# A change to a kernel

A Trainium2 kernel in Tile for eight cores. Each change is traced through the code before it is run; then its result is given, and at the end why.

## The inputs

From the reference program:

~~~python
kernel_name = 'mk_seq_preln_d1_jaxref_r2_9c740d'
~~~

The reference program's inputs, by name, type and shape, before any split over the cores:

~~~text
L0_attn_x: bfloat16 [8, 1024, 512]
L0_attn_W_DQ: bfloat16 [512, 128]
L0_attn_W_UQ: bfloat16 [128, 512]
L0_attn_W_QR: bfloat16 [128, 256]
L0_attn_W_DKV: bfloat16 [512, 128]
L0_attn_W_UK: bfloat16 [128, 512]
L0_attn_W_UV: bfloat16 [128, 512]
L0_attn_W_KR: bfloat16 [512, 16]
L0_attn_W_O: bfloat16 [512, 512]
L0_ffn_w_gate: bfloat16 [1408, 512]
L0_ffn_w_up: bfloat16 [1408, 512]
L0_ffn_w_down: bfloat16 [512, 1408]
~~~

## The kernel

This version passes the check below.

~~~python
import ml_dtypes
import numpy as np
from concourse import mybir
BF = mybir.dt.bfloat16
F32 = mybir.dt.float32
U16 = mybir.dt.uint16
U32 = mybir.dt.uint32
ALU = mybir.AluOpType
ACTF = mybir.ActivationFunctionType
AX = mybir.AxisListType
CORES = ("core_a", "core_b", "hbm")
S, D, H, DH, DR = 1024, 512, 16, 32, 16
SCALE = 1.0 / float(np.sqrt(np.float32(48.0)))
C80 = 80.0 * SCALE
def input_shard_spec():
    return {
        "L0_attn_x": (CORES, None, None),
        "L0_ffn_w_gate": ("hbm", ("core_a", "core_b")),
        "L0_ffn_w_up": ("hbm", ("core_a", "core_b")),
        "L0_ffn_w_down": (CORES, None),
    }
def _tables():
    inv = 10000.0 ** (-np.arange(0, DR, 2, dtype=np.float32) / DR)
    ang = np.arange(S, dtype=np.float32)[None, :] * inv[:, None]
    cos = np.repeat(np.cos(ang), 2, axis=0).astype(np.float32)
    sin = np.repeat(np.sin(ang), 2, axis=0).astype(np.float32)
    cs = np.concatenate([cos, sin], 0)
    tq = np.concatenate([np.ones((32, S), np.float32), cs] * 2, 0)
    selk = np.zeros((32, 128), np.float32)
    for d in range(16):
        for o in (32, 48, 96, 112):
            selk[d, o + d] = 1.0
            selk[16 + d, o + d] = 1.0
    ident = np.eye(128, dtype=np.float32)
    onehot = np.zeros((4, 128, 32), np.float32)
    sel = np.zeros((4, 128, 128), np.float32)
    for g in range(4):
        onehot[g, :, g] = 1.0
        if g == 0:
            onehot[g, :, 4:] = 1.0
        for r in range(4):
            sel[g, 32 * r + g, 32 * r:32 * r + 32] = 1.0
    bfc = np.zeros((128, 128 + 128 + 128 + 512), np.float32)
    bfc[:, 0:128] = ident
    bfc[:, 128:256] = np.tile(selk, (4, 1))
    bfc[:, 256:384] = onehot.transpose(1, 0, 2).reshape(128, 128)
    bfc[:, 384:896] = sel.transpose(1, 0, 2).reshape(128, 512)
    return tq, np.tile(cs, (4, 1)), bfc.astype(ml_dtypes.bfloat16)
def kernel(tc, ins, outs):
    nc = tc.nc
    out = outs[0]
    V, SC, G, PE = nc.vector, nc.scalar, nc.gpsimd, nc.tensor
    tq_np, cs_np, bfc_np = _tables()
    tq_d = nc.inline_tensor(tq_np)
    cs_d = nc.inline_tensor(cs_np)
    bfc_d = nc.inline_tensor(bfc_np)
    import contextlib
    with contextlib.ExitStack() as st:
        pool = lambda name, bufs: st.enter_context(tc.sbuf_pool(name=name, bufs=bufs))
        pp = lambda name, bufs: st.enter_context(tc.psum_pool(name=name, bufs=bufs))
        cst = pool("cst", 1)
        lnp = pool("lnp", 2)
        ppool = pool("pp", 4)
        fp = pool("fp", 2)
        ob_p = pool("ob", 2)
        ps_s = pp("ps_s", 2)
        ps_o = pp("ps_o", 1)
        ps_u = pp("ps_u", 1)
        ps_a = pp("ps_a", 1)
        ps_b = pp("ps_b", 1)
        wq1_cm = tc.sbuf_pool(name="wq1", bufs=1)
        wq1 = wq1_cm.__enter__()
        xt = cst.tile([128, 8, 512], BF, name="xt")
        xv = ins["L0_attn_x"][:, :, :].rearrange("o (t p) d -> p (o t) d", p=128)
        nc.sync.dma_start(out=xt[:, 0:2, :], in_=xv[:, 0:2, :])
        wdq = cst.tile([128, 4, 128], BF, name="wdq")
        wdkv = cst.tile([128, 4, 128], BF, name="wdkv")
        wkr0 = cst.tile([128, 4, 16], BF, name="wkr0")
        wuq0 = cst.tile([128, 512], BF, name="wuq0")
        wqr0 = cst.tile([128, 256], BF, name="wqr0")
        wuk0 = cst.tile([128, 512], BF, name="wuk0")
        wuv = cst.tile([128, 512], BF, name="wuv")
        wo = cst.tile([128, 4, 512], BF, name="wo")
        tq = cst.tile([128, S], F32, name="tq")
        cst32 = cst.tile([128, S], F32, name="cst32")
        bfc = cst.tile([128, 896], BF, name="bfc")
        kview = lambda n: ins[n][:, :].rearrange("(c p) m -> p c m", p=128)
        nc.scalar.dma_start(out=bfc[:], in_=bfc_d[:, :])
        nc.scalar.dma_start(out=wdq[:], in_=kview("L0_attn_W_DQ"))
        nc.scalar.dma_start(out=wdkv[:], in_=kview("L0_attn_W_DKV"))
        nc.gpsimd.dma_start(out=wkr0[:], in_=kview("L0_attn_W_KR"))
        nc.sync.dma_start(out=wuq0[:], in_=ins["L0_attn_W_UQ"][:, :])
        nc.sync.dma_start(out=wqr0[:], in_=ins["L0_attn_W_QR"][:, :])
        nc.sync.dma_start(out=wuk0[:], in_=ins["L0_attn_W_UK"][:, :])
        nc.sync.dma_start(out=wuv[:], in_=ins["L0_attn_W_UV"][:, :])
        nc.scalar.dma_start(out=cst32[:], in_=cs_d[:, :])
        nc.sync.dma_start(out=tq[:], in_=tq_d[:, :])
        wn = wq1.tile([128, 2112], BF, name="wn")
        gv = lambda n: ins[n][:, :].rearrange("(i p) k -> p i k", p=64)
        wn_g = wn[:, 0:1408].rearrange("p (i k) -> p i k", k=128)
        nc.sync.dma_start(out=wn_g[0:64], in_=gv("L0_ffn_w_gate"))
        nc.sync.dma_start(out=wn_g[64:128], in_=gv("L0_ffn_w_up"))
        nc.sync.dma_start(out=wn[0:64, 1408:2112], in_=ins["L0_ffn_w_down"][:, 0:704])
        nc.sync.dma_start(out=wn[64:128, 1408:2112], in_=ins["L0_ffn_w_down"][:, 704:1408])
        for c in range(1, 4):
            nc.sync.dma_start(out=xt[:, 2 * c:2 * c + 2, :], in_=xv[:, 2 * c:2 * c + 2, :])
        nc.sync.dma_start(out=wo[:], in_=kview("L0_attn_W_O"))
        ident = bfc[:, 0:128]
        selk = bfc[:, 128:256]
        onehot = lambda g: bfc[:, 256 + 32 * g:288 + 32 * g]
        sel = lambda g: bfc[:, 384 + 128 * g:512 + 128 * g]
        mhalf = cst.tile([128, 2], F32, name="mhalf")
        V.memset(mhalf[:], -0.5)
        wkr = cst.tile([128, 4, 32], BF, name="wkr")
        wqp = cst.tile([128, 16, 64], BF, name="wqp")
        wkp = cst.tile([128, 16, 64], BF, name="wkp")
        def swap_pairs(dst, src):
            d = dst.rearrange("p h (i t) -> p h i t", t=2)
            s = src.rearrange("p h (i t) -> p h i t", t=2)
            G.tensor_scalar_mul(out=d[:, :, :, 0], in0=s[:, :, :, 1], scalar1=-1.0)
            G.tensor_copy(out=d[:, :, :, 1], in_=s[:, :, :, 0])
        G.tensor_copy(out=wkr[:, :, 0:16], in_=wkr0[:])
        swap_pairs(wkr[:, :, 16:32], wkr0[:])
        G.tensor_copy(out=wqp[:, :, 0:32], in_=wuq0[:].rearrange("p (h d) -> p h d", d=32))
        qr0 = wqr0[:].rearrange("p (h d) -> p h d", d=16)
        G.tensor_copy(out=wqp[:, :, 32:48], in_=qr0)
        swap_pairs(wqp[:, :, 48:64], qr0)
        G.memset(wkp[:], 0.0)
        G.tensor_copy(out=wkp[:, :, 0:32], in_=wuk0[:].rearrange("p (h d) -> p h d", d=32))
        kT = cst.tile([128, 8, S], BF, name="kT")
        vS = cst.tile([128, 8, 512], BF, name="vS")
        qTs, x2s = [], []
        mine = wq1.tile([128, 2112], BF, name="mine")
        allw = cst.tile([128, 8, 2112], BF, name="allw")
        def ln_stats(src, tag):
            mv = lnp.tile([128, 2, 2], F32, name="mv" + tag)
            for t in range(2):
                stt = lnp.tile([128, 6], F32, name="st" + tag)
                V.bn_stats(out=stt[:], in_=src(t))
                V.bn_aggr(out=mv[:, t, :], in_=stt[:])
            ve = lnp.tile([128, 2], F32, name="ve" + tag)
            V.tensor_scalar_add(out=ve[:], in0=mv[:, :, 1], scalar1=1e-5)
            rs = lnp.tile([128, 2], F32, name="rs" + tag)
            G.tensor_tensor(out=rs[:], in0=ve[:], in1=mhalf[:], op=ALU.pow)
            return mv, rs
        def project(ci):
            c0 = 256 * ci
            mv, rs = ln_stats(lambda t: xt[:, 2 * ci + t, :], "1")
            xn = lnp.tile([128, 2, 512], BF, name="xn")
            xnT = lnp.tile([128, 4, 256], BF, name="xnT")
            pt = ps_a.tile([128, 4, 256], BF, name="pt", tag="a")
            for t in range(2):
                V.tensor_scalar(out=xn[:, t, :], in0=xt[:, 2 * ci + t, :], scalar1=mv[:, t, 0:1],
                                scalar2=rs[:, t:t + 1], op0=ALU.subtract, op1=ALU.mult)
                for c in range(4):
                    PE.transpose(pt[:, c, 128 * t:128 * t + 128], xn[:, t, 128 * c:128 * c + 128], ident)
            SC.copy(out=xnT[:], in_=pt[:])
            pc = ps_b.tile([128, 512], F32, name="pc", tag="b")
            for c in range(4):
                PE.matmul(pc[:, 0:256], wdq[:, c, :], xnT[:, c, :], start=(c == 0), stop=(c == 3))
            for c in range(4):
                PE.matmul(pc[:, 256:512], wdkv[:, c, :], xnT[:, c, :], start=(c == 0), stop=(c == 3))
            cT = lnp.tile([128, 512], BF, name="cT")
            SC.copy(out=cT[:], in_=pc[:])
            pk = ps_a.tile([128, 256], F32, name="pk", tag="a")
            for c in range(4):
                PE.matmul(pk[32 * c:32 * c + 32, :], wkr[:, c, :], xnT[:, c, :], start=True, stop=True)
            krp = lnp.tile([128, 256], BF, name="krp")
            V.tensor_tensor(out=krp[:], in0=pk[:], in1=cst32[:, c0:c0 + 256], op=ALU.mult)
            qT = lnp.tile([128, 8, 256], BF, name="qT")
            for pr in range(0, 8, 2):
                pq = ps_b.tile([128, 2, 256], F32, name="pq", tag="b")
                for z in range(2):
                    PE.matmul(pq[:, z, :], wqp[:, 2 * (pr + z):2 * (pr + z) + 2, :], cT[:, 0:256], start=True, stop=True)
                V.tensor_tensor(out=qT[:, pr:pr + 2, :], in0=pq[:],
                                in1=tq[:, c0:c0 + 256].unsqueeze(1).to_broadcast([128, 2, 256]), op=ALU.mult)
                pkk = ps_a.tile([128, 2, 256], F32, name="pkk", tag="a")
                for z in range(2):
                    PE.matmul(pkk[:, z, :], wkp[:, 2 * (pr + z):2 * (pr + z) + 2, :], cT[:, 256:512], start=True, stop=False)
                    PE.matmul(pkk[:, z, :], selk, krp[:], start=False, stop=True)
                SC.copy(out=kT[:, pr:pr + 2, c0:c0 + 256], in_=pkk[:])
            for t in range(2):
                pv = ps_b.tile([128, 512], F32, name="pv", tag="b")
                PE.matmul(pv[:], cT[:, 256 + 128 * t:384 + 128 * t], wuv[:], start=True, stop=True)
                SC.copy(out=vS[:, 2 * ci + t, :], in_=pv[:])
            qTs.append(qT)
        def attention(ci):
            qT = qTs[ci]
            psum_u = ps_u.tile([128, 256], F32, name="sums")
            osb = lnp.tile([128, 4, 256], BF, name="osb")
            oT = lnp.tile([128, 4, 256], BF, name="oT")
            for g in range(4):
                po = ps_o.tile([128, 256], F32, name="po")
                for u in range(ci + 1):
                    diag = u == ci
                    w = 384 if diag else 512
                    for pr in (2 * g, 2 * g + 1):
                        sp = ps_s.tile([128, 2, 512], F32, name="sp")
                        for jj in range(2):
                            j = 2 * u + jj
                            q0 = 128 if (diag and jj == 1) else 0
                            for a in range(2):
                                PE.matmul(sp[:, a, 256 * jj:256 * jj + 256 - q0],
                                          kT[64 * a:64 * a + 64, pr, 128 * j:128 * j + 128],
                                          qT[64 * a:64 * a + 64, pr, q0:256], start=True, stop=True)
                        pb = ppool.tile([128, 2, 512], BF, name="pb")
                        SC.activation(out=pb[:, :, 0:w], in_=sp[:, :, 0:w], func=ACTF.Exp, scale=SCALE)
                        if diag:
                            blk = pb[:, :, :].rearrange("p a (b q) -> p a b q", b=2)[:, :, :, 0:128]
                            G.affine_select(out=blk, in_=blk, pattern=[[0, 2], [0, 2], [1, 128]], base=0,
                                            channel_multiplier=-1, compare_op=ALU.is_ge, fill=0.0)
                        for jj in range(2):
                            j = 2 * u + jj
                            q0 = 128 if (diag and jj == 1) else 0
                            for a in range(2):
                                h = 2 * pr + a
                                r = h % 4
                                rhs = pb[:, a, 256 * jj:256 * jj + 256 - q0]
                                PE.matmul(po[32 * r:32 * r + 32, q0:256], vS[:, j, 32 * h:32 * h + 32], rhs,
                                          start=(j == 0), stop=(j == 2 * ci + 1), skip_group_check=True)
                                PE.matmul(psum_u[32 * r:32 * r + 32, q0:256], onehot(g), rhs,
                                          start=(j == 0 and g == 0), stop=(j == 2 * ci + 1 and g == 3), skip_group_check=True)
                SC.copy(out=osb[:, g, :], in_=po[:])
            rec = lnp.tile([128, 256], BF, name="rec")
            with nc.allow_low_precision(reason="softmax normaliser in bf16"):
                V.reciprocal(out=rec[:], in_=psum_u[:])
            for g in range(4):
                pbc = ps_a.tile([128, 256], F32, name="pbc", tag="a")
                PE.matmul(pbc[:], sel(g), rec[:], start=True, stop=True)
                V.tensor_tensor(out=oT[:, g, :], in0=pbc[:], in1=osb[:, g, :], op=ALU.mult)
            x2 = lnp.tile([128, 2, 512], F32, name="x2")
            for t in range(2):
                pw = ps_b.tile([128, 512], F32, name="pw", tag="b")
                for g in range(4):
                    PE.matmul(pw[:], oT[:, g, 128 * t:128 * t + 128], wo[:, g, :], start=(g == 0), stop=(g == 3))
                V.tensor_tensor(out=x2[:, t, :], in0=pw[:], in1=xt[:, 2 * ci + t, :], op=ALU.add)
            x2s.append(x2)
        def prep_weights():
            wq = wq1.tile([128, 2112], BF, name="wq")
            wscs = []
            for (f0, f1) in ((0, 1408), (1408, 2112)):
                n = f1 - f0
                nb = n // 16
                am = wq1.tile([128, nb], F32, name=f"wam{f0}")
                V.tensor_reduce(out=am[:], in_=wn[:, f0:f1].rearrange("p (b e) -> p b e", e=16), op=ALU.max, axis=AX.X,
                                apply_absolute_value=True)
                sc = wq1.tile([128, nb], F32, name=f"wsc{f0}")
                V.tensor_scalar(out=sc[:], in0=am[:], scalar1=1.0 / 6.0, scalar2=1e-12, op0=ALU.mult, op1=ALU.max)
                ri = wq1.tile([128, nb], F32, name=f"wri{f0}")
                V.reciprocal(out=ri[:], in_=sc[:])
                V.tensor_scalar_mul(out=ri[:], in0=ri[:], scalar1=1.0 - 2.0 ** -21)
                vt = wq1.tile([128, 1408], F32, name="wv")
                mt = wq1.tile([128, 1408], F32, name="wm")
                v, m = vt[:, 0:n], mt[:, 0:n]
                e16 = lambda t: t.rearrange("p (b e) -> p b e", e=16)
                V.tensor_tensor(out=e16(v), in0=e16(wn[:, f0:f1]), in1=ri[:].unsqueeze(2).to_broadcast([128, nb, 16]), op=ALU.mult)
                V.tensor_scalar(out=m.bitcast(U32), in0=v.bitcast(U32), scalar1=0x7F800000, scalar2=0x00400000,
                                op0=ALU.bitwise_and, op1=ALU.bitwise_or)
                V.tensor_scalar(out=m, in0=m, scalar1=1.5, scalar2=float(2 ** 22), op0=ALU.max, op1=ALU.mult)
                V.tensor_tensor(out=v, in0=v, in1=m, op=ALU.add)
                V.tensor_tensor(out=v, in0=v, in1=m, op=ALU.subtract)
                if f0 == 0:
                    V.tensor_tensor(out=wq[:, 0:1408].rearrange("p (i e b) -> p i b e", e=16, b=8),
                                    in0=v.rearrange("p (i b e) -> p i b e", e=16, b=8),
                                    in1=sc[:].rearrange("p (i b) -> p i b", b=8).unsqueeze(3).to_broadcast([128, 11, 8, 16]),
                                    op=ALU.mult)
                else:
                    V.tensor_tensor(out=wq[:, 1408:2112].rearrange("p (e b) -> p b e", e=16), in0=e16(v),
                                    in1=sc[:].unsqueeze(2).to_broadcast([128, 44, 16]), op=ALU.mult)
            for (i0, i1) in ((0, 6), (6, 11)):
                n = i1 - i0
                pw = ps_a.tile([128, 6, 128], BF, name="pwt", tag="a")
                for i in range(i0, i1):
                    PE.transpose(pw[:, i - i0, :], wq[:, 128 * i:128 * i + 128], ident)
                for gu in range(2):
                    src = pw[:, 0:n, 64 * gu:64 * gu + 64].rearrange("p i (b e) -> p i b e", e=16)
                    dst = mine[:, 704 * gu:704 * gu + 704].rearrange("p (e i b) -> p i b e", e=16, b=4)[:, i0:i1]
                    V.tensor_copy(out=dst, in_=src)
            wd = wq[:, 1408:2112]
            lo, hi = ident[0:64, 0:64], ident[64:128, 64:128]
            p0 = ps_a.tile([128, 6, 64], BF, name="pd0", tag="a")
            p1 = ps_b.tile([128, 6, 64], BF, name="pd1", tag="b")
            for q in range(5):
                PE.transpose(p0[:, q, :], wd[0:64, 128 * q:128 * q + 128], lo)
            PE.transpose(p0[0:64, 5, :], wd[0:64, 640:704], lo)
            for q in range(5):
                PE.transpose(p1[:, 1 + q, :], wd[64:128, 64 + 128 * q:192 + 128 * q], hi)
            PE.transpose(p1[64:128, 0, :], wd[64:128, 0:64], hi)
            md = mine[:, 1408:2112].rearrange("p (q m) -> p q m", m=64)
            V.tensor_copy(out=md[:, 0:5, :], in_=p0[:, 0:5, :])
            V.tensor_copy(out=md[0:64, 5, :], in_=p0[0:64, 5, :])
            V.tensor_copy(out=md[:, 6:11, :], in_=p1[:, 1:6, :])
            V.tensor_copy(out=md[64:128, 5, :], in_=p1[64:128, 0, :])
            with tc.collective(replica_groups=[list(range(8))], shared_outs=[allw[:]], sems=1) as cc:
                (rv,) = cc.sems
                cc.remote_dma_broadcast_einops(allw[:], mine[:], remote_sem=rv, repeat="R p f -> S p R f")
                cc.wait_inc(rv, 16, acquire=[allw[:]])
        def quant(h, o, b, tag, dst, mul):
            n = o * 16 * b
            hv = h.rearrange("p (o e b) -> p o e b", e=16, b=b)
            am = fp.tile([128, o, b], F32, name="am" + tag)
            V.tensor_reduce(out=am[:], in_=hv.rearrange("p o e b -> p o b e"), op=ALU.max, axis=AX.X,
                            apply_absolute_value=True)
            V.tensor_scalar(out=am[:], in0=am[:], scalar1=1.0 / 6.0, scalar2=1e-12 / mul, op0=ALU.mult, op1=ALU.max)
            sc = fp.tile([128, o, b], BF, name="sc" + tag)
            ri = fp.tile([128, o, b], BF, name="ri" + tag)
            V.tensor_scalar_mul(out=sc[:], in0=am[:], scalar1=mul)
            with nc.allow_low_precision(reason="block scale in bf16"):
                V.reciprocal(out=ri[:], in_=am[:])
            bc = lambda t: t.unsqueeze(2).to_broadcast([128, o, 16, b])
            q4 = lambda t: t.rearrange("p (o e b) -> p o e b", e=16, b=b)
            v = fp.tile([128, n], BF, name="v" + tag)
            m = fp.tile([128, n], BF, name="m" + tag)
            V.tensor_tensor(out=q4(v[:]), in0=hv, in1=bc(ri[:]), op=ALU.mult)
            V.tensor_scalar(out=m[:].bitcast(U16), in0=v[:].bitcast(U16), scalar1=0x7F80, scalar2=0x0040,
                            op0=ALU.bitwise_and, op1=ALU.bitwise_or)
            V.tensor_scalar(out=m[:], in0=m[:], scalar1=1.5, scalar2=64.0, op0=ALU.max, op1=ALU.mult)
            V.tensor_tensor(out=v[:], in0=v[:], in1=m[:], op=ALU.add)
            V.tensor_tensor(out=v[:], in0=v[:], in1=m[:], op=ALU.subtract)
            G.tensor_tensor(out=q4(dst), in0=q4(v[:]), in1=bc(sc[:]), op=ALU.mult)
        def ffn(ci):
            x2 = x2s[ci]
            mv, rs = ln_stats(lambda t: x2[:, t, :], "2")
            ob = ob_p.tile([128, 2, 512], BF, name="ob")
            for t in range(2):
                xn = fp.tile([128, 512], BF, name="xn2")
                V.tensor_scalar(out=xn[:].rearrange("p (c e b) -> p c b e", e=16, b=8),
                                in0=x2[:, t, :].rearrange("p (c b e) -> p c b e", e=16, b=8),
                                scalar1=mv[:, t, 0:1], scalar2=rs[:, t:t + 1], op0=ALU.subtract, op1=ALU.mult)
                xq = fp.tile([128, 512], BF, name="xq")
                quant(xn[:], 4, 8, "x", xq[:], 1.0)
                pt = ps_a.tile([128, 4, 128], BF, name="ptx", tag="a")
                for c in range(4):
                    PE.transpose(pt[:, c, :], xq[:, 128 * c:128 * c + 128], ident)
                xqT = fp.tile([128, 4, 128], BF, name="xqT")
                SC.copy(out=xqT[:], in_=pt[:])
                h = fp.tile([128, 1408], BF, name="h")
                for cc in range(4):
                    hf, o = cc // 2, 352 * (cc % 2)
                    pg = ps_a.tile([128, 352], F32, name="pg", tag="a")
                    pu = ps_b.tile([128, 352], F32, name="pu", tag="b")
                    for c in range(4):
                        PE.matmul(pg[:], xqT[:, c, :], allw[:, 2 * c + hf, o:o + 352], start=(c == 0), stop=(c == 3))
                    for c in range(4):
                        PE.matmul(pu[:], xqT[:, c, :], allw[:, 2 * c + hf, 704 + o:704 + o + 352], start=(c == 0), stop=(c == 3))
                    th = fp.tile([128, 352], BF, name="th")
                    SC.activation(out=th[:], in_=pg[:], func=ACTF.Tanh, scale=0.5)
                    us = fp.tile([128, 352], BF, name="us")
                    SC.copy(out=us[:], in_=pu[:])
                    V.scalar_tensor_tensor(out=th[:], in0=th[:], scalar=1.0, in1=pg[:], op0=ALU.add, op1=ALU.mult)
                    G.tensor_tensor(out=h[:, 352 * cc:352 * cc + 352], in0=th[:], in1=us[:], op=ALU.mult)
                hq = fp.tile([128, 1408], BF, name="hq")
                quant(h[:], 2, 44, "h", hq[:], 0.5)
                hT = fp.tile([128, 11, 128], BF, name="hT")
                for (q0, q1, ps, tg) in ((0, 6, ps_a, "a"), (6, 11, ps_b, "b")):
                    ph = ps.tile([128, 6, 128], BF, name="ph" + tg, tag=tg)
                    for q in range(q0, q1):
                        PE.transpose(ph[:, q - q0, :], hq[:, 128 * q:128 * q + 128], ident)
                    SC.copy(out=hT[:, q0:q1, :], in_=ph[:, 0:q1 - q0, :])
                pdn = ps_b.tile([128, 8, 64], F32, name="pdn", tag="b")
                for q in range(11):
                    PE.matmul(pdn[:], hT[:, q, :], allw[:, :, 1408 + 64 * q:1472 + 64 * q], start=(q == 0), stop=(q == 10))
                V.tensor_tensor(out=ob[:, t, :], in0=pdn[:].rearrange("p r m -> p (r m)"), in1=x2[:, t, :], op=ALU.add)
            ev = ev_p.tile([128, 8, 1024], BF, name="ev")
            with tc.collective(replica_groups=[list(range(8))], shared_outs=[ev[:]], sems=1) as cc:
                (rv,) = cc.sems
                cc.remote_dma_broadcast_einops(ev[:], ob[:].rearrange("p t d -> p (t d)"), remote_sem=rv, repeat="R p f -> S p R f")
                cc.wait_inc(rv, 16, acquire=[ev[:]])
            for t in range(2):
                r0 = 256 * ci + 128 * t
                nc.sync.dma_start(out=out[:, r0:r0 + 128, :].rearrange("r p d -> p r d"), in_=ev[:, :, 512 * t:512 * t + 512])
        project(0)
        prep_weights()
        wq1_cm.__exit__(None, None, None)
        ev_p = st.enter_context(tc.sbuf_pool(name="evp", bufs=1, reuse_waits="tile"))
        project(1)
        attention(0)
        project(2)
        attention(1)
        ffn(0)
        project(3)
        attention(2)
        ffn(1)
        attention(3)
        ffn(2)
        ffn(3)
~~~

## The check

Each version is built for the chip and then run in the instruction-level simulator with its race detector on. The run must end, and the outputs must be finite and agree with the reference within bounds. A version can fail by a data race, a semaphore race, a deadlock, NaN or inf, wrong values, a read of memory that it has not written, or a refusal by the build. The simulator fills memory that was never written with NaN and refuses most reads of bytes that still belong to an earlier tile. Tile gives a tile its slot at its first write; tiles of one tag take their slots in the order in which the code first writes them, while other ready work may be reordered; a deadlock over slots is found when the kernel is built.

## Change 1, to the kernel above

~~~diff
--- before.py
+++ after.py
@@ -62,6 +62,8 @@
         lnp = pool("lnp", 2)
         ppool = pool("pp", 4)
         fp = pool("fp", 2)
+        fp4 = pool("fp4", 4)
+        fp3 = pool("fp3", 3)
         ob_p = pool("ob", 2)
         ps_s = pp("ps_s", 2)
         ps_o = pp("ps_o", 1)
@@ -145,100 +147,132 @@
             return mv, rs
         def project(ci):
             c0 = 256 * ci
-            mv, rs = ln_stats(lambda t: xt[:, 2 * ci + t, :], "1")
-            xn = lnp.tile([128, 2, 512], BF, name="xn")
-            xnT = lnp.tile([128, 4, 256], BF, name="xnT")
-            pt = ps_a.tile([128, 4, 256], BF, name="pt", tag="a")
-            for t in range(2):
-                V.tensor_scalar(out=xn[:, t, :], in0=xt[:, 2 * ci + t, :], scalar1=mv[:, t, 0:1],
-                                scalar2=rs[:, t:t + 1], op0=ALU.subtract, op1=ALU.mult)
+            L = {}
+            def p_ln():
+                mv, rs = ln_stats(lambda t: xt[:, 2 * ci + t, :], "1")
+                xn = lnp.tile([128, 2, 512], BF, name="xn")
+                for t in range(2):
+                    V.tensor_scalar(out=xn[:, t, :], in0=xt[:, 2 * ci + t, :], scalar1=mv[:, t, 0:1],
+                                    scalar2=rs[:, t:t + 1], op0=ALU.subtract, op1=ALU.mult)
+                L["xn"] = xn
+            def p_tr():
+                xnT = lnp.tile([128, 4, 256], BF, name="xnT")
+                pt = ps_a.tile([128, 4, 256], BF, name="pt", tag="a")
+                for t in range(2):
+                    for c in range(4):
+                        PE.transpose(pt[:, c, 128 * t:128 * t + 128], L["xn"][:, t, 128 * c:128 * c + 128], ident)
+                SC.copy(out=xnT[:], in_=pt[:])
+                L["xnT"] = xnT
+            def p_c():
+                xnT = L["xnT"]
+                pc = ps_b.tile([128, 512], F32, name="pc", tag="b")
                 for c in range(4):
-                    PE.transpose(pt[:, c, 128 * t:128 * t + 128], xn[:, t, 128 * c:128 * c + 128], ident)
-            SC.copy(out=xnT[:], in_=pt[:])
-            pc = ps_b.tile([128, 512], F32, name="pc", tag="b")
-            for c in range(4):
-                PE.matmul(pc[:, 0:256], wdq[:, c, :], xnT[:, c, :], start=(c == 0), stop=(c == 3))
-            for c in range(4):
-                PE.matmul(pc[:, 256:512], wdkv[:, c, :], xnT[:, c, :], start=(c == 0), stop=(c == 3))
-            cT = lnp.tile([128, 512], BF, name="cT")
-            SC.copy(out=cT[:], in_=pc[:])
-            pk = ps_a.tile([128, 256], F32, name="pk", tag="a")
-            for c in range(4):
-                PE.matmul(pk[32 * c:32 * c + 32, :], wkr[:, c, :], xnT[:, c, :], start=True, stop=True)
-            krp = lnp.tile([128, 256], BF, name="krp")
-            V.tensor_tensor(out=krp[:], in0=pk[:], in1=cst32[:, c0:c0 + 256], op=ALU.mult)
-            qT = lnp.tile([128, 8, 256], BF, name="qT")
-            for pr in range(0, 8, 2):
-                pq = ps_b.tile([128, 2, 256], F32, name="pq", tag="b")
-                for z in range(2):
-                    PE.matmul(pq[:, z, :], wqp[:, 2 * (pr + z):2 * (pr + z) + 2, :], cT[:, 0:256], start=True, stop=True)
-                V.tensor_tensor(out=qT[:, pr:pr + 2, :], in0=pq[:],
-                                in1=tq[:, c0:c0 + 256].unsqueeze(1).to_broadcast([128, 2, 256]), op=ALU.mult)
-                pkk = ps_a.tile([128, 2, 256], F32, name="pkk", tag="a")
-                for z in range(2):
-                    PE.matmul(pkk[:, z, :], wkp[:, 2 * (pr + z):2 * (pr + z) + 2, :], cT[:, 256:512], start=True, stop=False)
-                    PE.matmul(pkk[:, z, :], selk, krp[:], start=False, stop=True)
-                SC.copy(out=kT[:, pr:pr + 2, c0:c0 + 256], in_=pkk[:])
-            for t in range(2):
-                pv = ps_b.tile([128, 512], F32, name="pv", tag="b")
-                PE.matmul(pv[:], cT[:, 256 + 128 * t:384 + 128 * t], wuv[:], start=True, stop=True)
-                SC.copy(out=vS[:, 2 * ci + t, :], in_=pv[:])
-            qTs.append(qT)
+                    PE.matmul(pc[:, 0:256], wdq[:, c, :], xnT[:, c, :], start=(c == 0), stop=(c == 3))
+                for c in range(4):
+                    PE.matmul(pc[:, 256:512], wdkv[:, c, :], xnT[:, c, :], start=(c == 0), stop=(c == 3))
+                cT = lnp.tile([128, 512], BF, name="cT")
+                SC.copy(out=cT[:], in_=pc[:])
+                pk = ps_a.tile([128, 256], F32, name="pk", tag="a")
+                for c in range(4):
+                    PE.matmul(pk[32 * c:32 * c + 32, :], wkr[:, c, :], xnT[:, c, :], start=True, stop=True)
+                krp = lnp.tile([128, 256], BF, name="krp")
+                V.tensor_tensor(out=krp[:], in0=pk[:], in1=cst32[:, c0:c0 + 256], op=ALU.mult)
+                qT = lnp.tile([128, 8, 256], BF, name="qT")
+                qTs.append(qT)
+                L.update(cT=cT, krp=krp, qT=qT)
+            def p_q(pr):
+                def f():
+                    pq = ps_b.tile([128, 2, 256], F32, name="pq", tag="b")
+                    for z in range(2):
+                        PE.matmul(pq[:, z, :], wqp[:, 2 * (pr + z):2 * (pr + z) + 2, :], L["cT"][:, 0:256], start=True, stop=True)
+                    V.tensor_tensor(out=L["qT"][:, pr:pr + 2, :], in0=pq[:],
+                                    in1=tq[:, c0:c0 + 256].unsqueeze(1).to_broadcast([128, 2, 256]), op=ALU.mult)
+                return f
+            def p_k(pr):
+                def f():
+                    pkk = ps_a.tile([128, 2, 256], F32, name="pkk", tag="a")
+                    for z in range(2):
+                        PE.matmul(pkk[:, z, :], wkp[:, 2 * (pr + z):2 * (pr + z) + 2, :], L["cT"][:, 256:512], start=True, stop=False)
+                        PE.matmul(pkk[:, z, :], selk, L["krp"][:], start=False, stop=True)
+                    SC.copy(out=kT[:, pr:pr + 2, c0:c0 + 256], in_=pkk[:])
+                return f
+            def p_v(t):
+                def f():
+                    pv = (ps_b if t else ps_a).tile([128, 512], F32, name=f"pv{t}", tag="b" if t else "a")
+                    PE.matmul(pv[:], L["cT"][:, 256 + 128 * t:384 + 128 * t], wuv[:], start=True, stop=True)
+                    SC.copy(out=vS[:, 2 * ci + t, :], in_=pv[:])
+                return f
+            steps = [(p_ln, 0.0, 0.0, 0.0), (p_tr, 0.55, 1.0, 4.0), (p_c, 1.2, 0.5, 1.2)]
+            for i, pr in enumerate((0, 2, 4, 6)):
+                steps.append((p_q(pr), 0.3, 0.0, 0.9 if i == 0 else 0.2))
+                steps.append((p_k(pr), 0.55, 0.5, 0.2))
+                if i == 0:
+                    steps.append((p_v(0), 0.3, 0.5, 0.3))
+                    steps.append((p_v(1), 0.3, 0.5, 0.3))
+            return steps
         def attention(ci):
-            qT = qTs[ci]
-            psum_u = ps_u.tile([128, 256], F32, name="sums")
-            osb = lnp.tile([128, 4, 256], BF, name="osb")
-            oT = lnp.tile([128, 4, 256], BF, name="oT")
-            for g in range(4):
-                po = ps_o.tile([128, 256], F32, name="po")
-                for u in range(ci + 1):
-                    diag = u == ci
-                    w = 384 if diag else 512
-                    for pr in (2 * g, 2 * g + 1):
-                        sp = ps_s.tile([128, 2, 512], F32, name="sp")
-                        for jj in range(2):
-                            j = 2 * u + jj
-                            q0 = 128 if (diag and jj == 1) else 0
-                            for a in range(2):
-                                PE.matmul(sp[:, a, 256 * jj:256 * jj + 256 - q0],
-                                          kT[64 * a:64 * a + 64, pr, 128 * j:128 * j + 128],
-                                          qT[64 * a:64 * a + 64, pr, q0:256], start=True, stop=True)
-                        pb = ppool.tile([128, 2, 512], BF, name="pb")
-                        SC.activation(out=pb[:, :, 0:w], in_=sp[:, :, 0:w], func=ACTF.Exp, scale=SCALE)
-                        if diag:
-                            blk = pb[:, :, :].rearrange("p a (b q) -> p a b q", b=2)[:, :, :, 0:128]
-                            G.affine_select(out=blk, in_=blk, pattern=[[0, 2], [0, 2], [1, 128]], base=0,
-                                            channel_multiplier=-1, compare_op=ALU.is_ge, fill=0.0)
-                        for jj in range(2):
-                            j = 2 * u + jj
-                            q0 = 128 if (diag and jj == 1) else 0
-                            for a in range(2):
-                                h = 2 * pr + a
-                                r = h % 4
-                                rhs = pb[:, a, 256 * jj:256 * jj + 256 - q0]
+            units = [(g, u, pr) for g in range(4) for u in range(ci + 1) for pr in (2 * g, 2 * g + 1)]
+            A = {}
+            last = 2 * ci + 1
+            def qk(n):
+                g, u, pr = units[n]
+                qT = qTs[ci]
+                diag = u == ci
+                w = 384 if diag else 512
+                sp = ps_s.tile([128, 2, 512], F32, name="sp")
+                for jj in range(2):
+                    j = 2 * u + jj
+                    q0 = 128 if (diag and jj == 1) else 0
+                    for a in range(2):
+                        PE.matmul(sp[:, a, 256 * jj:256 * jj + 256 - q0],
+                                  kT[64 * a:64 * a + 64, pr, 128 * j:128 * j + 128],
+                                  qT[64 * a:64 * a + 64, pr, q0:256], start=True, stop=True)
+                pb = ppool.tile([128, 2, 512], BF, name="pb")
+                SC.activation(out=pb[:, :, 0:w], in_=sp[:, :, 0:w], func=ACTF.Exp, scale=SCALE)
+                if diag:
+                    blk = pb[:, :, :].rearrange("p a (b q) -> p a b q", b=2)[:, :, :, 0:128]
+                    G.affine_select(out=blk, in_=blk, pattern=[[0, 2], [0, 2], [1, 128]], base=0,
+                                    channel_multiplier=-1, compare_op=ALU.is_ge, fill=0.0)
+                A[n] = pb
+            def av(n):
+                g, u, pr = units[n]
+                diag = u == ci
+                pb = A.pop(n)
+                if n == 0:
+                    A["u"] = ps_u.tile([128, 256], F32, name="sums")
+                    A["osb"] = lnp.tile([128, 4, 256], BF, name="osb")
+                if u == 0 and pr == 2 * g:
+                    A["po"] = ps_o.tile([128, 256], F32, name="po")
+                po, pu = A["po"], A["u"]
+                for jj in range(2):
+                    j = 2 * u + jj
+                    q0 = 128 if (diag and jj == 1) else 0
+                    for what in range(2):
+                        for a in range(2):
+                            h = 2 * pr + a
+                            r = h % 4
+                            rhs = pb[:, a, 256 * jj:256 * jj + 256 - q0]
+                            if what == 0:
                                 PE.matmul(po[32 * r:32 * r + 32, q0:256], vS[:, j, 32 * h:32 * h + 32], rhs,
-                                          start=(j == 0), stop=(j == 2 * ci + 1), skip_group_check=True)
-                                PE.matmul(psum_u[32 * r:32 * r + 32, q0:256], onehot(g), rhs,
-                                          start=(j == 0 and g == 0), stop=(j == 2 * ci + 1 and g == 3), skip_group_check=True)
-                SC.copy(out=osb[:, g, :], in_=po[:])
-            rec = lnp.tile([128, 256], BF, name="rec")
-            with nc.allow_low_precision(reason="softmax normaliser in bf16"):
-                V.reciprocal(out=rec[:], in_=psum_u[:])
-            for g in range(4):
-                pbc = ps_a.tile([128, 256], F32, name="pbc", tag="a")
-                PE.matmul(pbc[:], sel(g), rec[:], start=True, stop=True)
-                V.tensor_tensor(out=oT[:, g, :], in0=pbc[:], in1=osb[:, g, :], op=ALU.mult)
-            x2 = lnp.tile([128, 2, 512], F32, name="x2")
-            for t in range(2):
-                pw = ps_b.tile([128, 512], F32, name="pw", tag="b")
-                for g in range(4):
-                    PE.matmul(pw[:], oT[:, g, 128 * t:128 * t + 128], wo[:, g, :], start=(g == 0), stop=(g == 3))
-                V.tensor_tensor(out=x2[:, t, :], in0=pw[:], in1=xt[:, 2 * ci + t, :], op=ALU.add)
-            x2s.append(x2)
+                                          start=(j == 0), stop=(j == last), skip_group_check=True)
+                            else:
+                                PE.matmul(pu[32 * r:32 * r + 32, q0:256], onehot(g), rhs,
+                                          start=(j == 0 and g == 0), stop=(j == last and g == 3), skip_group_check=True)
+                if u == ci and pr == 2 * g + 1:
+                    SC.copy(out=A["osb"][:, g, :], in_=po[:])
+                if n == len(units) - 1:
+                    usb = lnp.tile([128, 256], F32, name="usb")
+                    SC.copy(out=usb[:], in_=pu[:])
+                    rec = lnp.tile([128, 256], BF, name="rec")
+                    with nc.allow_low_precision(reason="softmax normaliser in bf16"):
+                        V.reciprocal(out=rec[:], in_=usb[:])
+                    recs[ci] = (rec, A["osb"])
+            return units, qk, av
+        recs = {}
         def prep_weights():
             wq = wq1.tile([128, 2112], BF, name="wq")
             wscs = []
-            for (f0, f1) in ((0, 1408), (1408, 2112)):
+            for (f0, f1) in ((0, 768), (768, 1408), (1408, 2112)):
                 n = f1 - f0
                 nb = n // 16
                 am = wq1.tile([128, nb], F32, name=f"wam{f0}")
@@ -249,8 +283,8 @@
                 ri = wq1.tile([128, nb], F32, name=f"wri{f0}")
                 V.reciprocal(out=ri[:], in_=sc[:])
                 V.tensor_scalar_mul(out=ri[:], in0=ri[:], scalar1=1.0 - 2.0 ** -21)
-                vt = wq1.tile([128, 1408], F32, name="wv")
-                mt = wq1.tile([128, 1408], F32, name="wm")
+                vt = wq1.tile([128, 768], F32, name="wv")
+                mt = wq1.tile([128, 768], F32, name="wm")
                 v, m = vt[:, 0:n], mt[:, 0:n]
                 e16 = lambda t: t.rearrange("p (b e) -> p b e", e=16)
                 V.tensor_tensor(out=e16(v), in0=e16(wn[:, f0:f1]), in1=ri[:].unsqueeze(2).to_broadcast([128, nb, 16]), op=ALU.mult)
@@ -259,10 +293,10 @@
                 V.tensor_scalar(out=m, in0=m, scalar1=1.5, scalar2=float(2 ** 22), op0=ALU.max, op1=ALU.mult)
                 V.tensor_tensor(out=v, in0=v, in1=m, op=ALU.add)
                 V.tensor_tensor(out=v, in0=v, in1=m, op=ALU.subtract)
-                if f0 == 0:
-                    V.tensor_tensor(out=wq[:, 0:1408].rearrange("p (i e b) -> p i b e", e=16, b=8),
+                if f0 < 1408:
+                    V.tensor_tensor(out=wq[:, f0:f1].rearrange("p (i e b) -> p i b e", e=16, b=8),
                                     in0=v.rearrange("p (i b e) -> p i b e", e=16, b=8),
-                                    in1=sc[:].rearrange("p (i b) -> p i b", b=8).unsqueeze(3).to_broadcast([128, 11, 8, 16]),
+                                    in1=sc[:].rearrange("p (i b) -> p i b", b=8).unsqueeze(3).to_broadcast([128, n // 128, 8, 16]),
                                     op=ALU.mult)
                 else:
                     V.tensor_tensor(out=wq[:, 1408:2112].rearrange("p (e b) -> p b e", e=16), in0=e16(v),
@@ -319,68 +353,197 @@
             V.tensor_tensor(out=v[:], in0=v[:], in1=m[:], op=ALU.subtract)
             G.tensor_tensor(out=q4(dst), in0=q4(v[:]), in1=bc(sc[:]), op=ALU.mult)
         def ffn(ci):
-            x2 = x2s[ci]
-            mv, rs = ln_stats(lambda t: x2[:, t, :], "2")
-            ob = ob_p.tile([128, 2, 512], BF, name="ob")
-            for t in range(2):
-                xn = fp.tile([128, 512], BF, name="xn2")
-                V.tensor_scalar(out=xn[:].rearrange("p (c e b) -> p c b e", e=16, b=8),
-                                in0=x2[:, t, :].rearrange("p (c b e) -> p c b e", e=16, b=8),
-                                scalar1=mv[:, t, 0:1], scalar2=rs[:, t:t + 1], op0=ALU.subtract, op1=ALU.mult)
-                xq = fp.tile([128, 512], BF, name="xq")
-                quant(xn[:], 4, 8, "x", xq[:], 1.0)
-                pt = ps_a.tile([128, 4, 128], BF, name="ptx", tag="a")
-                for c in range(4):
-                    PE.transpose(pt[:, c, :], xq[:, 128 * c:128 * c + 128], ident)
-                xqT = fp.tile([128, 4, 128], BF, name="xqT")
-                SC.copy(out=xqT[:], in_=pt[:])
-                h = fp.tile([128, 1408], BF, name="h")
-                for cc in range(4):
+            F = {}
+            base = 256 * ci
+            def bcast(g):
+                def f():
+                    rec, osb = recs[ci]
+                    if g == 0:
+                        F["oT"] = lnp.tile([128, 4, 256], BF, name="oT")
+                        F["x2"] = lnp.tile([128, 2, 512], F32, name="x2")
+                        F["ob"] = ob_p.tile([128, 2, 512], BF, name="ob")
+                    ps, tg = ((ps_a, "a"), (ps_b, "b"))[g % 2]
+                    pbc = ps.tile([128, 256], F32, name="pbc" + tg, tag=tg)
+                    PE.matmul(pbc[:], sel(g), rec[:], start=True, stop=True)
+                    V.tensor_tensor(out=F["oT"][:, g, :], in0=pbc[:], in1=osb[:, g, :], op=ALU.mult)
+                return f
+            def wout(t):
+                def f():
+                    ps, tg = ((ps_a, "a"), (ps_b, "b"))[t]
+                    pw = ps.tile([128, 512], F32, name="pw" + tg, tag=tg)
+                    for g in range(4):
+                        PE.matmul(pw[:], F["oT"][:, g, 128 * t:128 * t + 128], wo[:, g, :], start=(g == 0), stop=(g == 3))
+                    V.tensor_tensor(out=F["x2"][:, t, :], in0=pw[:], in1=xt[:, 2 * ci + t, :], op=ALU.add)
+                    if t == 1:
+                        x2 = F["x2"]
+                        mv, rs = ln_stats(lambda t: x2[:, t, :], "2")
+                        for t2 in range(2):
+                            xn = fp.tile([128, 512], BF, name="xn2")
+                            V.tensor_scalar(out=xn[:].rearrange("p (c e b) -> p c b e", e=16, b=8),
+                                            in0=x2[:, t2, :].rearrange("p (c b e) -> p c b e", e=16, b=8),
+                                            scalar1=mv[:, t2, 0:1], scalar2=rs[:, t2:t2 + 1], op0=ALU.subtract, op1=ALU.mult)
+                            xq = fp4.tile([128, 512], BF, name="xq")
+                            quant(xn[:], 4, 8, "x", xq[:], 1.0)
+                            F["xq", t2] = xq
+                return f
+            def xtr(t):
+                def f():
+                    pt = ps_a.tile([128, 4, 128], BF, name="ptx", tag="a")
+                    for c in range(4):
+                        PE.transpose(pt[:, c, :], F["xq", t][:, 128 * c:128 * c + 128], ident)
+                    xqT = fp4.tile([128, 4, 128], BF, name="xqT")
+                    SC.copy(out=xqT[:], in_=pt[:])
+                    F["xqT", t] = xqT
+                    F["h", t] = fp3.tile([128, 1408], BF, name="h")
+                    F["hq", t] = fp3.tile([128, 1408], BF, name="hq")
+                return f
+            def gate(t, cc):
+                def f():
                     hf, o = cc // 2, 352 * (cc % 2)
                     pg = ps_a.tile([128, 352], F32, name="pg", tag="a")
+                    for c in range(4):
+                        PE.matmul(pg[:], F["xqT", t][:, c, :], allw[:, 2 * c + hf, o:o + 352], start=(c == 0), stop=(c == 3))
+                    th = fp.tile([128, 352], BF, name="th")
+                    SC.activation(out=th[:], in_=pg[:], func=ACTF.Tanh, scale=0.5)
+                    V.scalar_tensor_tensor(out=th[:], in0=th[:], scalar=1.0, in1=pg[:], op0=ALU.add, op1=ALU.mult)
+                    F["th"] = th
+                return f
+            def up(t, cc):
+                def f():
+                    hf, o = cc // 2, 352 * (cc % 2)
                     pu = ps_b.tile([128, 352], F32, name="pu", tag="b")
                     for c in range(4):
-                        PE.matmul(pg[:], xqT[:, c, :], allw[:, 2 * c + hf, o:o + 352], start=(c == 0), stop=(c == 3))
-                    for c in range(4):
-                        PE.matmul(pu[:], xqT[:, c, :], allw[:, 2 * c + hf, 704 + o:704 + o + 352], start=(c == 0), stop=(c == 3))
-                    th = fp.tile([128, 352], BF, name="th")
-                    SC.activation(out=th[:], in_=pg[:], func=ACTF.Tanh, scale=0.5)
+                        PE.matmul(pu[:], F["xqT", t][:, c, :], allw[:, 2 * c + hf, 704 + o:704 + o + 352], start=(c == 0), stop=(c == 3))
                     us = fp.tile([128, 352], BF, name="us")
                     SC.copy(out=us[:], in_=pu[:])
-                    V.scalar_tensor_tensor(out=th[:], in0=th[:], scalar=1.0, in1=pg[:], op0=ALU.add, op1=ALU.mult)
-                    G.tensor_tensor(out=h[:, 352 * cc:352 * cc + 352], in0=th[:], in1=us[:], op=ALU.mult)
-                hq = fp.tile([128, 1408], BF, name="hq")
-                quant(h[:], 2, 44, "h", hq[:], 0.5)
-                hT = fp.tile([128, 11, 128], BF, name="hT")
-                for (q0, q1, ps, tg) in ((0, 6, ps_a, "a"), (6, 11, ps_b, "b")):
-                    ph = ps.tile([128, 6, 128], BF, name="ph" + tg, tag=tg)
-                    for q in range(q0, q1):
-                        PE.transpose(ph[:, q - q0, :], hq[:, 128 * q:128 * q + 128], ident)
-                    SC.copy(out=hT[:, q0:q1, :], in_=ph[:, 0:q1 - q0, :])
-                pdn = ps_b.tile([128, 8, 64], F32, name="pdn", tag="b")
-                for q in range(11):
-                    PE.matmul(pdn[:], hT[:, q, :], allw[:, :, 1408 + 64 * q:1472 + 64 * q], start=(q == 0), stop=(q == 10))
-                V.tensor_tensor(out=ob[:, t, :], in0=pdn[:].rearrange("p r m -> p (r m)"), in1=x2[:, t, :], op=ALU.add)
-            ev = ev_p.tile([128, 8, 1024], BF, name="ev")
-            with tc.collective(replica_groups=[list(range(8))], shared_outs=[ev[:]], sems=1) as cc:
-                (rv,) = cc.sems
-                cc.remote_dma_broadcast_einops(ev[:], ob[:].rearrange("p t d -> p (t d)"), remote_sem=rv, repeat="R p f -> S p R f")
-                cc.wait_inc(rv, 16, acquire=[ev[:]])
+                    G.tensor_tensor(out=F["h", t][:, 352 * cc:352 * cc + 352], in0=F["th"][:], in1=us[:], op=ALU.mult)
+                    if cc % 2 == 1:
+                        sl = slice(704 * hf, 704 * hf + 704)
+                        quant(F["h", t][:, sl], 1, 44, "h", F["hq", t][:, sl], 0.5)
+                return f
+            def htr(t):
+                def f():
+                    hq = F["hq", t]
+                    hT = fp3.tile([128, 11, 128], BF, name="hT")
+                    for (q0, q1, ps, tg) in ((0, 5, ps_a, "a"), (5, 11, ps_b, "b")):
+                        ph = ps.tile([128, 6, 128], BF, name="ph" + tg, tag=tg)
+                        for q in range(q0, q1):
+                            PE.transpose(ph[:, q - q0, :], hq[:, 128 * q:128 * q + 128], ident)
+                        SC.copy(out=hT[:, q0:q1, :], in_=ph[:, 0:q1 - q0, :])
+                    F["hT", t] = hT
+                return f
+            def down(t):
+                def f():
+                    ps, tg = ((ps_a, "a"), (ps_b, "b"))[t]
+                    pdn = ps.tile([128, 8, 64], F32, name="pdn" + tg, tag=tg)
+                    for q in range(11):
+                        PE.matmul(pdn[:], F["hT", t][:, q, :], allw[:, :, 1408 + 64 * q:1472 + 64 * q], start=(q == 0), stop=(q == 10))
+                    V.tensor_tensor(out=F["ob"][:, t, :], in0=pdn[:].rearrange("p r m -> p (r m)"), in1=F["x2"][:, t, :], op=ALU.add)
+                return f
+            def send():
+                ev = ev_p.tile([128, 8, 1024], BF, name="ev")
+                with tc.collective(replica_groups=[list(range(8))], shared_outs=[ev[:]], sems=1) as cc:
+                    (rv,) = cc.sems
+                    cc.remote_dma_broadcast_einops(ev[:], F["ob"][:].rearrange("p t d -> p (t d)"), remote_sem=rv, repeat="R p f -> S p R f")
+                    cc.wait_inc(rv, 16, acquire=[ev[:]])
+                for t in range(2):
+                    r0 = base + 128 * t
+                    nc.sync.dma_start(out=out[:, r0:r0 + 128, :].rearrange("r p d -> p r d"), in_=ev[:, :, 512 * t:512 * t + 512])
+            st_ = [(bcast(0), 0.14, 0.0, 2.6)] + [(bcast(g), 0.14, 0.0, 0.35) for g in (1, 2, 3)]
+            st_ += [(wout(0), 1.1, 0.0, 0.8), (wout(1), 1.1, 0.0, 0.2)]
             for t in range(2):
-                r0 = 256 * ci + 128 * t
-                nc.sync.dma_start(out=out[:, r0:r0 + 128, :].rearrange("r p d -> p r d"), in_=ev[:, :, 512 * t:512 * t + 512])
-        project(0)
-        prep_weights()
-        wq1_cm.__exit__(None, None, None)
-        ev_p = st.enter_context(tc.sbuf_pool(name="evp", bufs=1, reuse_waits="tile"))
-        project(1)
-        attention(0)
-        project(2)
-        attention(1)
-        ffn(0)
-        project(3)
-        attention(2)
-        ffn(1)
-        attention(3)
-        ffn(2)
-        ffn(3)
+                st_.append((xtr(t), 0.3, 0.5, 9.5 if t == 0 else 0.0))
+                for cc in range(4):
+                    st_.append((gate(t, cc), 0.74, 0.35, 0.8 if cc == 0 else 0.0))
+                    st_.append((up(t, cc), 0.74, 0.35, 0.0))
+            for t in range(2):
+                st_.append((htr(t), 0.75, 1.3, 3.0 if t == 0 else 2.0))
+                st_.append((down(t), 2.95, 0.0, 1.6))
+            st_.append((send, 0.0, 0.0, 2.5))
+            return st_
+        def emit_all():
+            now, act = 0.0, 0.0
+            lag = 2
+            P = {0: project(0), 1: project(1), 2: project(2), 3: project(3)}
+            pready = {0: 0.0}
+            F, fready = {}, {}
+            astate = []
+            ci, n = 0, 0
+            att_ = attention(0)
+            done_units = []
+            started = -1
+            for k in range(2):
+                for (fn, pe, ac, gap) in P.pop(k):
+                    fn()
+                    now += pe
+                if k == 0:
+                    prep_weights()
+                    wq1_cm.__exit__(None, None, None)
+                    opened.append(st.enter_context(tc.sbuf_pool(name="evp", bufs=1, reuse_waits="tile")))
+            pq, ptime = [], 0.0
+            total = len(att_[0])
+            def a_step():
+                nonlocal ci, n, att_, now, act, pq
+                units, qk, av = att_
+                if n == 0 and ci + 2 in P:
+                    pq += P.pop(ci + 2)
+                if n < len(units):
+                    qk(n)
+                    act = max(act, now) + 0.92
+                    now += 0.27
+                pend.append((att_, n, ci))
+                n += 1
+                if len(pend) > lag:
+                    pop_av()
+                if n == len(units):
+                    if ci == 3:
+                        while pend:
+                            pop_av()
+                    ci += 1
+                    n = 0
+                    att_ = attention(ci) if ci < 4 else None
+            def pop_av():
+                nonlocal now
+                (un, _, av), m, c = pend.pop(0)
+                av(m)
+                now += 0.54
+                if m == len(un) - 1:
+                    F[c] = ffn(c)
+                    fready[c] = now + F[c][0][3]
+            pend = []
+            while att_ is not None or F or pq:
+                if att_ is not None and act - now < 0.4:
+                    a_step()
+                    continue
+                if pq and (ptime <= now or att_ is None):
+                    fn, pe, ac, gap = pq.pop(0)
+                    fn()
+                    now += pe
+                    act = max(act, now) + ac
+                    ptime = now + (pq[0][3] if pq else 0.0) + 0.3
+                    continue
+                cand = [c for c in sorted(F)[:2] if fready[c] <= now]
+                if cand:
+                    c = cand[0]
+                    fn, pe, ac, gap = F[c].pop(0)
+                    fn()
+                    now += pe
+                    act = max(act, now) + ac
+                    if F[c]:
+                        fready[c] = now + F[c][0][3]
+                    else:
+                        del F[c]
+                    continue
+                if att_ is not None and act - now < 1.6:
+                    a_step()
+                    continue
+                nxt = [fready[c] for c in sorted(F)[:2]] + ([ptime] if pq else []) + ([act - 0.3] if att_ is not None else [])
+                now = max(now + 0.01, min(nxt))
+        opened = []
+        class _EvPool:
+            def tile(self, *a, **k):
+                return opened[0].tile(*a, **k)
+        ev_p = _EvPool()
+        E = mybir.EngineType
+        with tc.manual_schedule(engines={E.PE, E.Activation, E.DVE, E.Pool}):
+            emit_all()
~~~

### Trace

1. Hunks in order.
- Pools `fp4` (4 slots) and `fp3` (3 slots) are added.
- `project` becomes a list of step closures. `pv` now alternates between tags a and b, and `qT` is declared in `p_c`.
- `attention` is split into `qk(n)` and `av(n)`. A new tile `usb` holds the sums, and `recs` carries `rec` and `osb`.
- `prep_weights` uses three column ranges, and `wv`/`wm` shrink to 768 columns.
- `ffn` becomes steps. `oT`, `x2` and `ob` live in `F`; `xq`, `xqT` are in `fp4` and `h`, `hq`, `hT` in `fp3`; the h quantisation goes in halves of 704.
- `emit_all` interleaves all of this under `tc.manual_schedule` for PE, ACT, DVE and Pool.

2. Space, since slots grew. Bytes per partition, padded to 32:
- `cst` 90784.
- `lnp`: large tiles 19456 (with `usb` 1024) plus eight small ones at 32, doubled, 39424.
- `pp` 8192.
- `fp`: `xn2` 1024, x set 2304, `th` and `us` 1408, h set 192+96+96+1408+1408 = 3200; doubled, 15872.
- `fp4` 4 × 2048 = 8192. `fp3` 3 × 8448 = 25344. `ob` 4096.
- `wq1`: `wn`, `mine`, `wq` 12672, `wv`+`wm` 6144, scale tiles 576+480+576 = 1632; 20448.

The sum is 212352. The Trainium skill's SBUF page gives about 208 KiB usable, about 212,800 bytes, so about 450 bytes remain. `evp` (16384) replaces `wq1` and is smaller. It fits, though any unprinted reservation above about 450 bytes would break it.

PSUM: `sp` is two banks in two slots, plus four single-bank pools: eight banks. Each re-tagged `pv`, `pbc`, `pw`, `pdn` is at most 2 KiB.

3. Weight ranges. (0,768) gives 48 blocks and `n // 128` = 6; (768,1408) gives 40 and 5; (1408,2112) gives 44. `wq[:, f0:f1]` with e=16, b=8 splits into 6 and 5 chunks, and both boundaries are multiples of 128, so the layout equals the former one. `vt[:, 0:n]` needs at most 768. Closed.

4. With a fixed order on four engines, does any instruction wait on one emitted later? The dangerous case is `qT`: `lnp` has two slots, so project 2's first `qT` write needs the last `qk` of attention 0, and PE would then stall behind `pq` in tag b. The clock in `emit_all` must be run.

Projects 0 and 1 cost 5.75 each, so `now` = 11.5, `act` = 0. `a_step` n=0 gives act 12.42, now 11.77. `p_ln` sets `ptime` 16.07. Units 1 to 4 bring now 14.47, act 16.10; the idle jump goes to 15.80. Unit 5 gives now 16.61, then `p_tr` gives now 17.16, act 18.16. Units 6 and 7 follow, now 18.78. Only then comes `p_c`, and `p_q(0)` is emitted near 21.6. All eight `qk` calls of attention 0 precede it. Closed for project 2.

5. Project 3 joins `pq` at attention 1's first unit, behind ten remaining project 2 steps. Does its `p_q(0)` come before attention 1's sixteenth `qk`? Continuing: `p_q(0)` of project 2 at 21.6, `p_k(0)` 22.7, `p_v` 24.1 and 25.3, `p_q(2)` 26.6, `p_k(2)` 27.8, `p_q(4)` 29.3, `p_k(4)` 31.2, `p_q(6)` 36.1. Units 14 and 15 are then emitted, now 38.05. `p_k(6)` follows at 38.9, and project 3's `p_ln` only at about 43.8. So slot reuse of qT1 is safe.

6. The opposite question: does attention 2 or 3 read `kT`, `qT` or `vS` before a project step wrote it?
- Attention 2 starts at 38.05 with only `p_k(6)` missing. That step covers pr 6 and 7, read in g=3 (n 18 to 23), and is emitted right after n=0.
- Project 3: `p_tr` at 48.4, `p_c` 53.3, `p_q(0)` 59.1, `p_k(0)` 61.8. Attention 2 ends at 65.54. `qTs[3]` exists then.
- `p_v(0)` comes before attention 3's n=0 and `p_v(1)` after n=1; chunks 6 and 7 are first read by `av(6)`.
- g=0 reads pr 0, 1, written by the first pair. g=1 begins at n=8; `p_q(2)` came after n=2 and `p_k(2)` after n=5. `p_q(4)` comes after n=8 and `p_k(4)` after n=11, needed from n=16 and n=22. `p_q(6)` comes near n=12, needed at n=24; `p_k(6)` soon after, needed at n=30.

No unwritten read.

7. `pb` slots: `pend` holds at most three before `pop_av`, and `pp` has four. `sp` is written and read within `qk`. `po` is copied at `u == ci and pr == 2 * g + 1` before the next g's `po` is written, because `pend` is FIFO. `sums` is copied into `usb` in the last `av`, before the next attention's `av(0)`.

8. Accumulation flags. `first_mm` clears a bank over the written quadrants (Trainium skill, PSUM). In `pu`, pr 0 starts quadrants 0 and 1 and pr 1 starts 2 and 3, each at j=0, g=0 over all 256 columns; later writes accumulate. Within one j the two heads of a pair occupy different quadrants, so splitting by `what` does not disturb a group. `po` and `pu` are in separate pools. In `p_c`, the second group's start comes after the first group's last matmul, so cleared bits do no harm.

9. Carried tiles. `osb(2)` reuses osb(0): all four `bcast` of ffn 0 are emitted by 28.5, while attention 2's first copy is after 41. `osb(3)` reuses osb(1): ffn 1's `bcast(3)` is at 47.4, attention 3 starts at 66. `rec` follows the same order. `x2` and `ob` have two slots, and `sorted(F)[:2]` keeps ffn 2 out until ffn 0 has run `send` and been deleted.

10. Two ffns interleave, so what of `th`, `hq`, `xq`? `th` lives from `gate` to `up`, one per ffn, two slots. `xq` needs at most four. `h` lives over one t, at most two. `hq` could want a fourth slot if ffn 1 reached `up(1,1)` before ffn 0's `htr(0)`. ffn 0 has priority, and its gaps of 0.8 and 3.0 leave far less than the roughly nine time units of PE work that ffn 1 would need. Three slots suffice. `hT` is consumed by the next step of its own ffn.

11. Half quantisation: `h` was already laid out as two blocks of 704 (`o=2`), so `quant(..., 1, 44, ...)` on each slice gives the same bytes. It runs after cc 1 and cc 3, when that half is complete. The `htr` split 0–5 and 5–11 fits six chunks.

12. Engines and names: `G.tensor_tensor` touches only SBUF; each DVE operation has one PSUM input; `usb` goes through ACT. `pend` is bound before `a_step` is called. `opened[0]` is filled after project 0, before any `send`. Every core emits the same order, so the collectives line up. How `manual_schedule` treats SP instructions is not printed.

13. Weighing: every slot wait found points to an earlier emission, and no read precedes its write. The riskiest access is the `qT` reuse in `p_q`, closed by the `p_tr` gap of 4.0 keeping `p_q(0)` behind the last `qk`. The remaining risk is the SBUF margin of about 450 bytes and unprinted builder behaviour. The forecast is a pass.

Verdict before the run: it passes the check (chance of passing: 77 in 100).

### Result

The version passed the check.

## Why change 1 passed

A near version deadlocked:

~~~text
concourse.bass_interp.DeadlockException: Deadlock detected!
Tile xq_1320 (needed by I-1335, InstTensorTensor from kernel.py::352) is waiting for a slot of tag 'xq' (without tag= or offset=, a tile's tag is its name) of pool 'fp' (bufs=2); all of that tag's slots are held by xq_1302, xq_983.
If the tiles on a line above must be live at the same time, raise bufs= for their tag or give some of them another tag.
Core 0, ins I-1374, InstTensorScalarAffineSelect from kernel.py::232 deadlocked waiting for instruction I-1335, InstTensorTensor from kernel.py::352 to start in instruction I-1374
[cut]
~~~

From that version to this one (the hunks that bear on the fault; 6 others are left out):

~~~diff
--- before.py
+++ after.py
@@ -63,4 +63,6 @@
         ppool = pool("pp", 4)
         fp = pool("fp", 2)
+        fp4 = pool("fp4", 4)
+        fp3 = pool("fp3", 3)
         ob_p = pool("ob", 2)
         ps_s = pp("ps_s", 2)
@@ -381,5 +383,5 @@
                                             in0=x2[:, t2, :].rearrange("p (c b e) -> p c b e", e=16, b=8),
                                             scalar1=mv[:, t2, 0:1], scalar2=rs[:, t2:t2 + 1], op0=ALU.subtract, op1=ALU.mult)
-                            xq = fp.tile([128, 512], BF, name="xq")
+                            xq = fp4.tile([128, 512], BF, name="xq")
                             quant(xn[:], 4, 8, "x", xq[:], 1.0)
                             F["xq", t2] = xq
@@ -521,5 +523,5 @@
                     ptime = now + (pq[0][3] if pq else 0.0) + 0.3
                     continue
-                cand = [c for c in sorted(F) if fready[c] <= now]
+                cand = [c for c in sorted(F)[:2] if fready[c] <= now]
                 if cand:
                     c = cand[0]
~~~

The riskiest place was the slots of `xq`. `wout(1)` emits both quantisations of a block at once, but `xtr(0)` and `xtr(1)` read them much later in PE's fixed order, so two blocks in flight hold up to four tiles. The lines that keep this right are `xq = fp4.tile(...)`, four slots, and `sorted(F)[:2]`, which admits a third block only after `send` of the oldest has been emitted and `del F[c]` has run.

The near version had `fp.tile` with two slots. Its message names `xq_983` and `xq_1302` as holders while `xq_1320`, needed by Pool's I-1335, waits; the affine_select I-1374 waits for I-1335. Likely `xq_983` is an earlier block's t=1 tile, and the other two are the next block's pair. Likely also, the transposes that free `xq_983` stand on PE behind `av` matmuls that need the masked `pb`, which closes the cycle.

The deciding rule comes from the message and the code: under a fixed order, where the releasing reader needs work that stands behind the waiting write, a tag needs as many slots as tiles are live before that reader is reached. Which of the two edits alone would suffice is not run.

On a chip. No chip run of this version is shown, and a pass in the simulator leaves that open.

The trace in hindsight. The forecast was right. Steps 9 and 10 decided it: `sorted(F)[:2]` and "`xq` needs at most four". Step 12 is false in "each DVE operation has one PSUM input": the bound is at most one, since `V.reciprocal` now reads only `usb` in SBUF; its conclusion stands. Recounted and correct: 212352 bytes with about 450 left, project cost 5.75, and the emission times up to project 3's `p_k(0)` at 61.8. Step 6 is false after that: `gate` also adds 0.35 to `act`, so attention 2 ends near 67.6, not 65.54. `p_v(1)` comes before attention 2's last unit, `p_q(2)` before attention 3's n=0 and `p_k(2)` after n=2. Each of these comes earlier against attention 3's units than the trace says, so its conclusion stands. Step 9's start of attention 3 at 66 moves to about 67.9, without effect. Step 13 ranked the `qT` reuse as riskiest, while the near run broke on `xq`. Step 10's three `hq` slots rest on an estimate of gaps. The pass settles the space margin in the build and step 12's doubt about `manual_schedule` for this kernel.

To carry over. When a change fixes the issue order of several engines and interleaves blocks, count for each tag the tiles written before their last reader is issued, and compare that with `bufs` and with the limit on blocks in flight.
